# A change to a kernel

A Trainium2 kernel in raw Bass. Each change is traced through the code before it is run; then its result is given, and at the end why.

## The inputs

From the reference program:

~~~python
kernel_name = 'mk_hybrid_d1_jaxref_r8_0b7c15'
~~~

The reference program's inputs, by name, type and shape:

~~~text
L0_attn_a_hidden_states: float32 [8, 512, 128]
L0_attn_a_Wq: float32 [128, 1024]
L0_attn_a_Wk: float32 [128, 1024]
L0_attn_a_Wv: float32 [128, 1024]
L0_attn_a_Wo: float32 [1024, 128]
L0_attn_a_rel_bias_table: float32 [32, 16]
L0_attn_b_Wq: float32 [128, 128]
L0_attn_b_bq: float32 [128]
L0_attn_b_Wk: float32 [128, 128]
L0_attn_b_bk: float32 [128]
L0_attn_b_Wv: float32 [128, 128]
L0_attn_b_bv: float32 [128]
L0_attn_b_dist_emb: float32 [255, 8]
L0_attn_b_Wo: float32 [128, 128]
L0_attn_b_bo: float32 [128]
L0_attn_b_ln_gamma: float32 [128]
L0_attn_b_ln_beta: float32 [128]
L0_ffn_wqkv: float32 [2, 128, 1536]
L0_ffn_q_scale: float32 [2, 64]
L0_ffn_k_scale: float32 [2, 64]
L0_ffn_wo: float32 [2, 512, 128]
L0_ffn_ln_g: float32 [2, 128]
L0_ffn_ln_b: float32 [2, 128]
L0_ffn_w1: float32 [2, 128, 682]
L0_ffn_b1: float32 [2, 682]
L0_ffn_w2: float32 [2, 341, 128]
L0_ffn_b2: float32 [2, 128]
~~~

## The kernel

This version passes the check below. Parts that the changes do not touch are left out, as marked.

~~~python
from contextlib import ExitStack
import numpy as np
import concourse.bass as bass
from concourse import mybir
ALU = mybir.AluOpType
ACT = mybir.ActivationFunctionType
AX = mybir.AxisListType
F32 = mybir.dt.float32
I32 = mybir.dt.int32
P = 128
BATCH, SEQ, DIM = 8, 512, 128
LT = SEQ // P
NT = BATCH * LT
BIG = 3.0e38
# ... lines 15 to 20 left out
HF, DF = 8, 64
# ... lines 22 to 25 left out
HID = 341
CHUNKS = [(0, 128), (128, 128), (256, HID - 256)]
# ... lines 28 to 32 left out
HB, DB = 16, 8
DIST_B = 255
SPLIT_ORDER = ([0, 0, 1, 1, 0, 2], [0, 1, 0, 1, 2, 0])
# ... lines 36 to 46 left out
def program(nc, arg):
# ... lines 48 to 51 left out
    def hold(eng, s, value):
        eng.wait_ge(s, value)
        eng.sem_inc(gate, 1)
# ... lines 55 to 63 left out
    xs = keep("xs", [P, NT, DIM])
    y = keep("y", [P, NT, DIM])
    ident = keep("ident", [P, P])
    ps = stack.enter_context(nc.psum_tensor("ps", [P, 8, 512], F32))
    x_loaded, out_stored = sem("x_loaded"), sem("out_stored")
    ident_ready, phase_done = sem("ident_ready"), sem("phase_done")
    residual_added, gate = sem("residual_added"), sem("gate")
# ... lines 71 to 79 left out
    ln_copied = starting("ln_copied", 2)
    RSQRT_STEPS = 10
    F_BARRIER = [4, 9]
    def add_block(dve, n):
# ... lines 84 to 93 stand in the diff
            nc.vector.scalar_tensor_tensor(t[1], t[0], -0.5, v, ALU.mult, ALU.mult).then_inc(step, 1)
            dve.wait_ge(step, at + 3 + 3 * k)
            nc.vector.scalar_tensor_tensor(out, t[1], 1.5, out, ALU.add, ALU.mult).then_inc(step, 1)
        dve.wait_ge(step, at + RSQRT_STEPS)
    def vector_ln(dve, k, kt=None, src=None, eps=LN_EPS):
        src = xs if src is None else src
        with dve.Fori(0, BATCH // 2) as bb:
            for q in range(2):
# ... lines 102 to 109 left out
                dve.sem_inc(gate, 1)
# ... lines 111 to 113 left out
                at = i * (RSQRT_STEPS + 1)
                nc.vector.tensor_scalar(ln_var[:, q, :], ln_mv[:, q, :, 1], eps, None, ALU.add).then_inc(ln_step, 1)
                dve.wait_ge(ln_step, at + 1)
                rsqrt(dve, ln_rstd[:, q, :], ln_var[:, q, :], [rs_t[:, 0, q, 0:LT], rs_t[:, 1, q, 0:LT]],
                      ln_step, at + 1)
# ... lines 119 to 121 left out
                for j in range(LT):
                    nc.vector.tensor_scalar(ln_rows[:, q, j, :], src[:, b * LT + j, :], ln_mv[:, q, j, 0:1],
                                            ln_rstd[:, q, j:j + 1], ALU.subtract, ALU.mult).then_inc(ln_rows_done, 1)
# ... lines 125 to 130 left out
    def tensor_ln(pe, k, kt):
        with pe.Fori(0, BATCH // 2) as bb:
            for q in range(2):
# ... lines 134 to 136 left out
                for j in range(LT):
                    last = nc.tensor.transpose(ps[:, 6 + q, j * P:(j + 1) * P], ln_rows[:, q, j, :], ident[:, :])
# ... lines 139 to 202 left out
    def sync_attn_a(sp):
        with sp.Fori(0, UNITS_A // 2) as i:
            for q in range(2):
# ... lines 206 to 208 left out
                for n, w in enumerate(("L0_attn_a_Wq", "L0_attn_a_Wk", "L0_attn_a_Wv")):
# ... lines 210 to 221 left out
    def scalar_attn_a_prep(act):
        for c in range(2):
            act.wait_ge(a_dist_filled, c + 1)
            nc.scalar.activation(a_bias[:, c * 512:(c + 1) * 512], ps[0:HA, c, :], ACT.Copy,
                                 scale=-1.0).then_inc(a_dist_moved, 1)
    def tensor_attn_a(pe):
# ... lines 228 to 246 left out
        def scores(u, par, a):
            lt, h = a // 2, a % 2
            if a == 0:
                pe.wait_ge(a_q_moved, u * 2 + 2)
                pe.wait_ge(a_k_moved, u + 1)
            pe.wait_ge(a_biased, u * 8 + a + 15)
            nc.tensor.matmul(ps[:, h, :], a_qT[:, par, h, lt * P:(lt + 1) * P], a_kT[:, par, :], start=True, stop=True).then_inc(a_scored, 1)
        def transpose_probs(u, a):
# ... lines 255 to 257 left out
            for rt in range(LT):
                last = nc.tensor.transpose(ps[:, 2 + r, rt * P:(rt + 1) * P], a_p[:, r, rt * P:(rt + 1) * P],
                                           ident[:, :])
            last.then_inc(a_pT_slot[r].filled, 1)
        def mix_values(u, par, lt):
            if lt == 0:
                pe.wait_ge(a_v_moved, u + 1)
                pe.wait_ge(a_oT_moved, u + 1)
            for h in range(2):
                a_pT_slot[h].wait_moved(pe, u * 4 + lt)
            for rt in range(LT):
                for h in range(2):
                    last = nc.tensor.matmul(ps[64 * h:64 * h + 64, 4 + par, lt * P:(lt + 1) * P],
                                            a_v[:, par, rt, DK * h:DK * h + DK], a_pT[:, lt % 2, h, rt, :],
                                            start=(rt == 0), stop=(rt == LT - 1))
            last.then_inc(a_pv, 1)
        def row_scales(u, par, busy):
# ... lines 275 to 279 left out
            for lt in range(LT):
                for h in range(2):
                    c = lt * 2 + h
                    last = nc.tensor.matmul(ps[64 * h:64 * h + 64, K_BANK, lt * P:(lt + 1) * P],
                                            a_rsum[:, par, c:c + 1].broadcast_to([P, DK]), ident[:, :],
# ... lines 285 to 296 left out
        def step(s, par, first, last):
            if not last:
                project(s + 1, 1 - par, 0 if first else 1)
            for lt in range(LT):
                for h in range(2):
                    transpose_probs(s, lt * 2 + h)
                    if lt < LT - 1:
                        scores(s, par, lt * 2 + 2 + h)
                    elif not last:
                        scores(s + 1, 1 - par, h)
                if lt >= 1:
                    mix_values(s, par, lt - 1)
                elif not first:
                    mix_values(s - 1, 1 - par, LT - 1)
                if lt == 1 and not first:
                    row_scales(s - 1, 1 - par, not last)
# ... lines 313 to 318 left out
        scores(0, 0, 0)
        scores(0, 0, 1)
        a_loop(pe, step)
        mix_values(UNITS_A - 1, 1, LT - 1)
        row_scales(UNITS_A - 1, 1, False)
# ... lines 324 to 327 left out
    def scalar_attn_a(act):
        def move_q(u, par):
            act.wait_ge(a_q_full, u + 1)
            for h in range(2):
                rows = slice(64 * h, 64 * h + 64)
                nc.scalar.activation(a_qT[rows, par, h, :], ps[rows, QV_BANK, :], ACT.Copy,
                                     scale=-1.0).then_inc(a_q_moved, 1)
# ... lines 335 to 343 left out
        def exps(u, par, a):
# ... lines 345 to 347 left out
            nc.scalar.activation(a_p[:, r, :], a_s[:, r, :], ACT.Exp, bias=a_min[:, r:r + 1],
                                 scale=-1.0, accum_out=a_sum[:, par, a:a + 1]).then_inc(a_exped, 1)
        def step(s, par, first, last):
            if not last:
                move_q(s + 1, 1 - par)
            for a in range(8):
# ... lines 354 to 357 left out
                elif not last:
# ... lines 359 to 370 left out
    def vector_attn_a(dve):
# ... lines 372 to 374 left out
        def bias_and_min(u, par, a):
# ... lines 376 to 381 left out
            dve.sem_inc(gate, 1)
            z = TABLE_W - SEQ - lt * P
            nc.vector.tensor_tensor_reduce(out=a_s[:, r, :], in0=ps[:, h, :], in1=a_table[:, par, h, z:z + SEQ],
                                           scale=1.0, scalar=BIG, op0=ALU.add, op1=ALU.min,
                                           accum_out=a_min[:, r:r + 1]).then_inc(a_biased, 1)
        def invert_sums(u, par):
            dve.wait_ge(a_exped, u * 8 + 10)
            nc.vector.reciprocal(a_rsum[:, par, :], a_sum[:, par, :]).then_inc(a_rsum_done, 1)
        def move_out(u, par):
# ... lines 391 to 393 left out
            nc.vector.tensor_tensor(a_oT[:, :], ps[:, 4 + par, :], a_scale[:, :], ALU.mult).then_inc(a_oT_moved, 1)
        def add_to_x(u):
# ... lines 396 to 398 left out
            nc.vector.tensor_tensor(rows, rows, ps[:, QV_BANK, :], ALU.add).then_inc(a_x_added, 1)
        def step(s, par, first, last):
            if not last:
                move_k(s + 1, 1 - par)
            for a in range(8):
                if a < 7:
                    bias_and_min(s, par, a + 1)
                elif not last:
# ... lines 407 to 431 left out
    f_ln = sb("f_ln", [P, 2])
    f_b1 = sb("f_b1", [P, 2, 3])
# ... lines 434 to 438 left out
    f_x = sb("f_x", [P, LT, DIM])
    f_hT = sb("f_hT", [P, SEQ + 1])
    f_sq = sb("f_sq", [P, 2 * INNER])
    f_ss = sb("f_ss", [P, 2, 17])
    f_rn = sb("f_rn", [P, 17])
    f_t = sb("f_t", [P, 2, 17])
# ... lines 445 to 455 left out
    f_sum = sb("f_sum", [P, 2, HF])
    f_rsum = sb("f_rsum", [P, 2, HF])
# ... lines 458 to 460 left out
    f_h2T = sb("f_h2T", [P, SEQ + 1])
    f_st = sb("f_st", [P, 6])
    f_mv = sb("f_mv", [P, 2])
    f_hn = sb("f_hn", [P, DIM])
    f_hnT = sb("f_hnT", [P, DIM])
    f_gelu = sb("f_gelu", [P, 3, P])
    f_hid = sb("f_hid", [P, 3, P])
    f_xb = sb("f_xb", [P, 2, DIM])
# ... lines 469 to 471 left out
    f_x_read = sem("f_x_read")
    f_xT_full, f_xT_moved = sem("f_xT_full"), starting("f_xT_moved", 2)
    f_qk_full, f_squared, f_turned = sem("f_qk_full"), sem("f_squared"), starting("f_turned", 3)
    f_ss_step, f_rsqrt_step, f_rn_ready = starting("f_ss_step", 2), sem("f_rsqrt_step"), sem("f_rn_ready")
# ... lines 476 to 478 left out
    f_scored, f_masked, f_exped = sem("f_scored"), starting("f_masked", 2), starting("f_exped", 4)
    f_pT_full, f_pT_moved, f_pv = starting("f_pT_full", 2), starting("f_pT_moved", 1), starting("f_pv", 4)
    f_inverted, f_scale_full, f_scale_moved = starting("f_inverted", 2), starting("f_scale_full", 2), sem("f_scale_moved")
    f_oT_moved, f_out_full, f_x_mid = starting("f_oT_moved", 1), sem("f_out_full"), sem("f_x_mid")
    f_x2T_full, f_x2T_moved, f_h2_full = sem("f_x2T_full"), starting("f_x2T_moved", 2), sem("f_h2_full")
    f_ln_step, f_hn_ready = sem("f_ln_step"), starting("f_hn_ready", 1)
    f_hnT_full, f_hnT_moved = starting("f_hnT_full", 1), starting("f_hnT_moved", 1)
    f_gate_full, f_value_full, f_gelued, f_hid_ready = (sem("f_gate_full"), sem("f_value_full"), starting("f_gelued", 3),
                                                        starting("f_hid_ready", 3))
    f_ff_full, f_xb_ready, f_y_stored = starting("f_ff_full", 1), sem("f_xb_ready"), starting("f_y_stored", 4)
    SCORES, SCALE, V, VALUE, GATE = 2, 3, 3, 3, 7
    xT, x2T, h2, hnT = (ps[:, 6, n * P:(n + 1) * P] for n in range(4))
    result = ps[:, 7, 3 * P:4 * P]
# ... lines 492 to 517 stand in the diff
            before(l, layer)
            ffn_layer(eng, layer, step)
            if after is not None:
                after(layer)
            barrier(eng, layer + F_BARRIER[call])
# ... lines 523 to 526 left out
    def sync_ffn(sp, call):
# ... lines 528 to 531 left out
        def before(l, layer):
# ... lines 533 to 536 left out
            for c, (at, w) in enumerate(CHUNKS):
                sp.dma_start(f_w2[0:w, c, :], arg["L0_ffn_w2"][l, at:at + w, :]).then_inc(done, 16)
                for half in range(2):
                    sp.dma_start(f_b1[0:w, half, c:c + 1],
                                 arg["L0_ffn_b1"][l, half * HID + at:half * HID + at + w].unsqueeze(1)).then_inc(done, 16)
            sp.dma_start(f_ln[:, 0:1], arg["L0_ffn_ln_g"][l].unsqueeze(1)).then_inc(done, 16)
            sp.dma_start(f_ln[:, 1:2], arg["L0_ffn_ln_b"][l].unsqueeze(1)).then_inc(done, 16)
            sp.dma_start(f_b2[:, :], arg["L0_ffn_b2"][l].unsqueeze(0).broadcast_to([P, DIM])).then_inc(done, 16)
# ... lines 545 to 551 stand in the diff
            hold(sp, f_pv, a.g * 4 + 4)
            sp.dma_start(f_vb[0:WINDOW, 1 - a.par, :], f_v[WINDOW:P, a.par, :]).then_inc(f_vb_loaded[1 - a.par], 16)
        def after(layer):
            for q in range(2):
                hold(sp, f_vb_loaded[q], (layer + 1) * (8 * NT) + 16)
        ffn_layers(sp, call, step, before, after)
    def pool_ffn(pool, call):
        for n, buf in enumerate((f_hT[DIM // 2:P, 0:1], f_h2T[DIM // 2:P, 0:1], f_qT[:, :, :, :], f_kT[:, :, 0:WINDOW],
                                 f_vb[:, :, :], f_pT[:, :, :, :], f_ss[:, 1, :])):
            nc.gpsimd.memset(buf, 1.0 if n == 6 else 0.0).then_inc(f_zeros, 1)
            pool.wait_ge(f_zeros, F_ZEROS * call + n + 1)
        def before(l, layer):
            pool.wait_ge(f_w_loaded, (layer + 1) * (16 * F_LOADS))
            pool.wait_ge(f_const_loaded, 48 * (call + 1))
            for h in range(2):
                swap = slice((1 - h) * 32, (1 - h) * 32 + 32)
                nc.gpsimd.tensor_tensor(f_cs[:, 0, :, :, h * 32:h * 32 + 32], f_angle[:, 0, :, :, h * 32:h * 32 + 32],
                                        f_gain[:, :, h * 32:h * 32 + 32].unsqueeze(1).broadcast_to([P, LT, 2, 32]),
                                        ALU.mult).then_inc(f_tabled, 1)
# ... lines 571 to 590 stand in the diff
                nc.gpsimd.tensor_tensor(f_rot[:, :], f_rc[:, :], f_rs[:, :], ALU.add).then_inc(f_rotated, 1)
                pool.wait_ge(f_rotated, a.g + 2)
                pool.wait_ge(f_rn_ready, a.g + 1)
                pool.wait_ge(f_qkT_full, a.g + 1)
                nc.gpsimd.tensor_tensor(f_qk[:, :].rearrange("p (h d) -> p h d", d=DF),
                                        f_rot[:, :].rearrange("p (h d) -> p h d", d=DF),
                                        f_rn[:, 0:16].unsqueeze(2).broadcast_to([P, 16, DF]),
                                        ALU.mult).then_inc(f_normed, 1)
        ffn_layers(pool, call, step, before)
    def tensor_ffn(pe, call):
        mm = nc.tensor.matmul
        def before(l, layer):
            pe.wait_ge(f_w_loaded, (layer + 1) * (16 * F_LOADS))
            pe.wait_ge(f_zeros, F_ZEROS * (call + 1))
        def scores(b, i):
            if i == 0:
                pe.wait_ge(f_qT_moved, b.g * 2 + 4)
                pe.wait_ge(f_kT_moved, b.g + 2)
            pe.wait_ge(f_masked, b.g * 8 + 2 * i + 2)
            for h in range(2):
                last = mm(ps[:, SCORES, h * KEYS:(h + 1) * KEYS], f_qT[:, h, i, :], f_kT[:, i, b.lt * P:b.lt * P + KEYS],
                          start=True, stop=True)
            last.then_inc(f_scored, 1)
        def transpose_probs(b, i):
            r = i % 2
            pe.wait_ge(f_exped, b.g * 8 + 2 * i + 6)
            pe.wait_ge(f_pT_moved, b.g * 4 + i + 1)
            for h in range(2):
                nc.tensor.transpose(ps[:, 4, h * P:(h + 1) * P], f_p[:, r, h, WINDOW:KEYS], ident[:, :])
                last = nc.tensor.transpose(ps[0:WINDOW, 4, (2 + h) * P:(3 + h) * P], f_p[:, r, h, 0:WINDOW], ident[:, :])
            last.then_inc(f_pT_full, 1)
        def mix_values(b, i):
            if i == 0:
                pe.wait_ge(f_v_moved, b.g + 1)
                pe.wait_ge(f_vb_loaded[b.par], b.g * 8 + (16 if b.par == 0 else 24))
                pe.wait_ge(f_oT_moved, b.g + 1)
            pe.wait_ge(f_pT_moved, b.g * 4 + i + 2)
            for n, vals in enumerate((f_v, f_vb)):
                for h in range(2):
                    c = (2 * i + h) * DF
# ... lines 631 to 694 stand in the diff
                pe.wait_ge(f_kT_moved, a.g + 1)
                h = f_hT[:, a.lt * P:(a.lt + 1) * P]
                mm(ps[:, 0, :], h, f_wqkv[:, 0:INNER], start=True, stop=True)
                mm(ps[:, 1, :], h, f_wqkv[:, INNER:2 * INNER], start=True, stop=True).then_inc(f_qk_full, 1)
            if c is not None:
                pe.wait_ge(f_x2T_moved, c.g * 2 + 4)
                nc.tensor.transpose(h2, f_h2T[:, c.lt * P:(c.lt + 1) * P], ident[:, :]).then_inc(f_h2_full, 1)
            if a is not None:
                if d is not None:
                    pe.wait_ge(f_scale_moved, d.g + 1)
                elif b is not None:
                    pe.wait_ge(f_v_moved, a.g)
                mm(ps[:, V, :], h, f_wqkv[:, 2 * INNER:3 * INNER], start=True, stop=True).then_inc(f_v_full, 1)
            if b is not None:
# ... lines 709 to 728 stand in the diff
                    for i in range(PAIRS_F):
                        last = nc.tensor.transpose(ps[:, k, i * P:(i + 1) * P],
                                                   f_qk[:, k * INNER + i * P:k * INNER + (i + 1) * P], ident[:, :])
# ... lines 732 to 742 stand in the diff
            nc.scalar.activation(out, src, ACT.Copy).then_inc(done, 1)
        def before(l, layer):
            act.wait_ge(f_w_loaded, (layer + 1) * (16 * F_LOADS))
            act.wait_ge(f_zeros, F_ZEROS * (call + 1))
        def exps(b, i):
            r = i % 2
            if i == 0:
                act.wait_ge(f_inverted, b.g + 1)
            act.wait_ge(f_pT_full, b.g * 4 + i + 1)
            for h in range(2):
                act.wait_ge(f_masked, b.g * 8 + 2 * i + h + 3)
                nc.scalar.activation(f_p[:, r, h, :], f_s[:, r, h, :], ACT.Exp, bias=f_min[:, r, h:h + 1], scale=-1.0,
                                     accum_out=f_sum[:, b.par, 2 * i + h:2 * i + h + 1]).then_inc(f_exped, 1)
        def shifted(buf, src, tile, done):
            at, half = tile.lt * P, DIM // 2
            copy(buf[0:half, at:at + P], src[0:half, :], done)
            copy(buf[half:P, at + 1:at + P + 1], src[half:P, :], done)
        def move_probs(b, i):
# ... lines 761 to 777 stand in the diff
                act.wait_ge(f_qk_full, a.g + 1)
                act.wait_ge(f_ss_step, a.g * 2 + 1)
                nc.scalar.activation(f_sq[:, :], ps[:, 0:2, :].rearrange("p b n -> p (b n)"),
                                     ACT.Square).then_inc(f_squared, 1)
# ... lines 782 to 785 left out
                    act.wait_ge(f_vb_loaded[0], a.g * 8 + 8)
                copy(f_v[:, a.par, :], ps[:, V, :], f_v_moved)
            if b is not None:
# ... lines 789 to 803 stand in the diff
            if a is not None:
                act.wait_ge(f_qkT_full, a.g + 2)
# ... lines 806 to 813 stand in the diff
        def before(l, layer):
            dve.wait_ge(f_w_loaded, (layer + 1) * (16 * F_LOADS))
            dve.wait_ge(f_zeros, F_ZEROS * (call + 1))
            dve.wait_ge(f_tabled, (layer + 1) * 4)
        def mask_and_min(b, i):
            r = i % 2
            dve.wait_ge(f_scored, b.g * 4 + i + 1)
            dve.wait_ge(f_exped, b.g * 8 + 2 * i + 2)
            dve.sem_inc(gate, 1)
            for h in range(2):
                nc.vector.tensor_tensor_reduce(out=f_s[:, r, h, :], in0=ps[:, SCORES, h * KEYS:(h + 1) * KEYS],
                                               in1=f_mask[:, 1 if b.lt == 0 else 0, :], scale=1.0, scalar=BIG,
                                               op0=ALU.add, op1=ALU.min, accum_out=f_min[:, r, h:h + 1]
                                               ).then_inc(f_masked, 1)
        def move_probs(b, i):
            dve.wait_ge(f_pT_full, b.g * 4 + i + 3)
            nc.vector.tensor_copy(f_pT[:, i % 2, 0:2, :].rearrange("p h l -> p (h l)"), ps[:, 4, 0:2 * P])
            nc.vector.tensor_copy(f_pT[0:WINDOW, i % 2, 2:4, :].rearrange("p h l -> p (h l)"),
                                  ps[0:WINDOW, 4, 2 * P:4 * P]).then_inc(f_pT_moved, 1)
        qk = ps[:, 0:2, :].rearrange("p b (h d) -> p b h d", d=DF)
        def turn_cos(a):
            dve.wait_ge(f_squared, a.g + 1)
            dve.wait_ge(f_rotated, a.g + 1)
            tt(f_rc[:, :].rearrange("p (b h d) -> p b h d", b=2, d=DF), qk,
               f_cs[:, 0, a.lt, :, :].unsqueeze(2).broadcast_to([P, 2, HF, DF]), ALU.mult).then_inc(f_turned, 1)
        def turn_sin(a):
            out = f_rs[:, :].rearrange("p (b h d) -> p b h d", b=2, d=DF)
            for h in range(2):
                to, src = slice(h * 32, h * 32 + 32), slice((1 - h) * 32, (1 - h) * 32 + 32)
                tt(out[:, :, :, to], qk[:, :, :, src],
                   f_cs[:, 1, a.lt, :, to].unsqueeze(2).broadcast_to([P, 2, HF, 32]), ALU.mult).then_inc(f_turned, 1)
        def sum_squares(a):
            nc.vector.tensor_reduce(f_ss[:, 0, 0:16], f_sq[:, :].rearrange("p (h d) -> p h d", d=DF), AX.X,
                                    ALU.add).then_inc(f_ss_step, 1)
        def clamp_squares(a):
            dve.wait_ge(f_ss_step, a.g * 2 + 3)
            ts(f_ss[:, 1, 0:16], f_ss[:, 0, 0:16], L2_EPS, None, ALU.max).then_inc(f_ss_step, 1)
        def statistics(c):
            at = c.g * 3
            dve.wait_ge(f_h2_full, c.g + 1)
            nc.vector.bn_stats(f_st[:, :], h2).then_inc(f_ln_step, 1)
            dve.wait_ge(f_ln_step, at + 1)
            dve.wait_ge(f_hn_ready, c.g + 1)
            dve.sem_inc(gate, 1)
# ... lines 858 to 864 stand in the diff
            if c is not None:
# ... lines 866 to 875 stand in the diff
                tt(f_oT[:, :], ps[:, 5, :], f_scale[:, :], ALU.mult).then_inc(f_oT_moved, 1)
            if b is not None:
                mask_and_min(b, 0)
            if c is not None:
                statistics(c)
            if a is not None:
                turn_cos(a)
# ... lines 883 to 924 stand in the diff
    UNITS_B = BATCH * HB // QB
    STACK = 6 * DB
    WIN = SEQ + P
    EW = 2 * SEQ
# ... lines 929 to 933 left out
    b_v_all = sb("b_v_all", [P, NT, DIM])
# ... lines 935 to 961 left out
    def sync_b_prep(sp):
# ... lines 963 to 971 left out
        for n, w in enumerate(("L0_attn_b_Wq", "L0_attn_b_Wk", "L0_attn_b_Wv")):
            sp.dma_start(b_w[:, n, :], arg[w]).then_inc(done, 16)
        for n, w in enumerate(("L0_attn_b_bq", "L0_attn_b_bk")):
# ... lines 975 to 992 left out
    def vector_b_prep(dve):
# ... lines 994 to 1000 left out
        chained(nc.vector.tensor_scalar(b_colq[:, :], b_col[:, 0:1], -float(DB) ** -0.5, None, ALU.mult))
        for n in range(2):
            dve.wait_ge(b_e_full, n + 1)
            chained(nc.vector.tensor_scalar(b_e32[:, 0, :], ps[0:STACK, 2 * n:2 * n + 2, :].rearrange("p b n -> p (b n)"),
                                            (1.0, -float(DB) ** -0.5)[n], None, ALU.mult))
# ... lines 1006 to 1009 left out
            chained(nc.vector.tensor_scalar(b_e32[:, 0, :], b_es[:, 0, :], b_pick[:, n, 0:1], None, ALU.mult))
            for k in (1, 2):
                out = b_e[:, n, :] if k == 2 else b_e32[:, 1, :]
                src = b_e32[:, 0, :] if k == 1 else b_e32[:, 1, :]
                chained(nc.vector.scalar_tensor_tensor(out, b_es[:, k, :], b_pick[:, n, k:k + 1], src, ALU.mult, ALU.add))
# ... lines 1015 to 1019 left out
        def step(b, q, i):
            hold(sp, b_v_moved, b + 1)
            sp.dma_start(b_in[:, q, :], b_yT[:, bass.ts(b, SEQ)]).then_inc(b_in_loaded[q], 16)
            hold(sp, b_split, b * 3 + 9)
            for n in range(2):
                sp.dma_start(split_dram[b, n].rearrange("s p t -> p s t"),
                             b_spl[:, q, :, n * SEQ:(n + 1) * SEQ]).then_inc(b_split_stored[q], 16)
# ... lines 1027 to 1031 left out
        def step(b, q, i):
            pe.wait_ge(b_in_loaded[q], i * 16 + 16)
            pe.wait_ge(b_qk_moved, b * 2 + 2)
            pe.wait_ge(b_v_moved, b + 1)
            for n in range(2):
                nc.tensor.matmul(ps[:, 4 * q + n, :], b_w[:, n, :], b_in[:, q, :], start=True, stop=True)
            for rt in range(LT):
                last = nc.tensor.matmul(ps[:, 4 * q + 2, rt * P:(rt + 1) * P], b_in[:, q, rt * P:(rt + 1) * P],
                                        b_w[:, 2, :], start=True, stop=True)
            last.then_inc(b_proj_full, 1)
        b0_loop(pe, step)
    def scalar_b0(act):
        act.wait_ge(b_const_loaded, 16 * B_CONST)
        act.wait_ge(b_e_step, 1)
        def step(b, q, i):
            act.wait_ge(b_proj_full, b + 1)
            act.wait_ge(b_resid, b * 2 + 2)
            nc.scalar.activation(b_qk32[:, q, 0:SEQ], ps[:, 4 * q, :], ACT.Identity, bias=b_colq[:, 0:1],
                                 scale=-float(DB) ** -0.5).then_inc(b_qk_moved, 1)
            nc.scalar.activation(b_qk32[:, q, SEQ:2 * SEQ], ps[:, 4 * q + 1, :], ACT.Identity,
                                 bias=b_col[:, 1:2]).then_inc(b_qk_moved, 1)
# ... lines 1053 to 1060 left out
        def step(b, q, i):
            for k in range(2):
                pool.wait_ge(b_split, b * 3 + 7 + k)
                src = b_qk32[:, q, :] if k == 0 else b_res[:, q, 0, :]
                nc.gpsimd.tensor_tensor(b_res[:, q, k, :], src, b_spl[:, q, k, :], ALU.subtract).then_inc(b_resid, 1)
        b0_loop(pool, step)
    def vector_b0(dve):
        def step(b, q, i):
            dve.wait_ge(b_proj_full, b + 1)
            nc.vector.tensor_tensor(b_v_all[:, bass.ts(b, LT), :], ps[:, 4 * q + 2, :].rearrange("p (t d) -> p t d", t=LT),
                                    b_bv[:, :].unsqueeze(1).broadcast_to([P, LT, DIM]), ALU.add).then_inc(b_v_moved, 1)
        b0_loop(dve, step)
        nc.vector.tensor_tensor(y[:, :, :], y[:, :, :], b_bo[:, :].unsqueeze(1).broadcast_to([P, NT, DIM]),
                                ALU.add).then_inc(b_e_step, 1)
# ... lines 1075 to 1087 left out
    def sync_b1_loads(pool):
        def step(u, q, i):
            hold(pool, b_st_stored[q], i * 32 + 32)
            hold(pool, b_rel_full[0], u * 16 + 16)
            hold(pool, b_rel_full[1], u * 16 + 16)
            for n in range(2):
                for g in range(6):
                    at = (n * 3 + SPLIT_ORDER[n][g]) * (P * SEQ)
                    src = bass.AP(split_dram.tensor, (u // QB) * (6 * P * SEQ) + (u % QB) * (QB * DB * SEQ) + at,
                                  [[SEQ, DB], [DB * SEQ, QB], [1, SEQ]])
                    pool.dma_start(b_st[n][DB * g:DB * g + DB, q, :, :], src).then_inc(b_st_loaded[q], 16)
        unit_loop(pool, step)
    def sync_b1(sp):
        def step(u, q, i):
            hold(sp, b_st_loaded[q], i * 192 + 192)
            for n in range(2):
                sp.dma_start(stack_dram[u, n], b_st[n][:, q, :, :]).then_inc(b_st_stored[q], 16)
            for lt in range(LT):
                for n in range(2):
                    hold(sp, b_rel_moved[n], u * 16 + (lt * QB + QB + 2))
                    dst = bass.AP(rel_dram[n].tensor,
                                  (u // QB) * (LT * HB * P * WIN) + (u % QB) * (QB * P * WIN) + lt * (HB * P * WIN),
                                  [[WIN, P], [P * WIN, QB], [1, WIN]])
                    sp.dma_start(dst, b_stage[n][:, lt % 2, :, :]).then_inc(b_rel_stored[n][lt % 2], 16)
# ... lines 1112 to 1116 left out
    def tensor_b1(pe):
        def step(u, q, i):
            pe.wait_ge(b_st_loaded[q], i * 192 + 192)
            for lt in range(LT):
                at = EW - WIN - lt * P
                for h in range(QB):
                    for n in range(2):
# ... lines 1124 to 1126 left out
                        nc.tensor.matmul(ps[:, bank, :], w, b_e[:, n, at:at + 512], start=True, stop=True)
                        nc.tensor.matmul(ps[:, bank + 1, 0:WIN - 512], w, b_e[:, n, at + 512:at + WIN],
# ... lines 1129 to 1131 left out
        def step(u, q, i):
            for lt in range(LT):
                eng.wait_ge(b_rel_stored[n][lt % 2], u * 32 + (16 * (lt // 2) + 16))
                for h in range(QB):
                    bank = 4 * n + 2 * (h % 2)
                    eng.wait_ge(b_rel_full[n], u * 16 + (lt * QB + h + 33))
                    move(b_stage[n][:, lt % 2, h, :], ps[:, bank:bank + 2, :].rearrange("p b n -> p (b n)")[:, 0:WIN])\
                        .then_inc(b_rel_moved[n], 1)
# ... lines 1140 to 1191 left out
        def step(u, q, i):
            for lt in range(LT):
                hold(sp, c_biased, u * TILES + (QB * lt + 4))
                src = bass.AP(rel_dram[0].tensor, (u // QB) * (LT * HB * P * WIN) + (u % QB) * (QB * P * WIN)
                              + (lt * HB * P * WIN + P - 1), [[WIN - 1, P], [P * WIN, QB], [1, SEQ]])
                sp.dma_start(c_rq[:, lt % 2, :, :], src).then_inc(c_rq_loaded[lt % 2], 16)
        unit_loop(sp, step)
    def tensor_b2(pe):
        def scores(u, q, a):
            lt, h, r = a // QB, a % QB, a % 2
            if a == 0:
                pe.wait_ge(c_loaded[q], (u // 2) * 80 + 80)
            pe.wait_ge(c_biased, u * TILES + (a + 7))
            nc.tensor.matmul(ps[:, r, :], c_st[:, q, 0, h, lt * P:(lt + 1) * P], c_st[:, q, 1, h, :],
                             start=True, stop=False)
            for rt in range(LT):
                last = nc.tensor.matmul(ps[:, r, rt * P:(rt + 1) * P], c_rk[:, q, rt, h, lt * P:(lt + 1) * P],
                                        ident[:, :], start=False, stop=(rt == LT - 1), is_transpose=True)
            last.then_inc(c_scored, 1)
# ... lines 1211 to 1217 left out
        def mix_values(u, q, lt):
            if lt == 0:
                pe.wait_ge(c_v_ready, u * QB + QB)
                pe.wait_ge(c_oT_moved, u + 1)
            for r in range(2):
                c_pT_slot[r].wait_moved(pe, u * 8 + (lt * 2 + 1))
            for rt in range(LT):
                for h in range(QB):
                    last = nc.tensor.matmul(ps[32 * h:32 * h + 32, 4 + q, lt * P:(lt + 1) * P], c_v[:, q, rt, h, :],
                                            c_pT[:, lt % 2, h, rt, :], start=(rt == 0), stop=(rt == LT - 1))
            last.then_inc(c_pv, 1)
        def row_scales(u, q):
            pe.wait_ge(c_inverted, u + 1)
            pe.wait_ge(c_scale_moved, u + 1)
            for lt in range(LT):
                for h in range(QB):
                    a = lt * QB + h
                    last = nc.tensor.matmul(ps[32 * h:32 * h + 32, 6, lt * P:(lt + 1) * P],
                                            c_rsum[:, q, a:a + 1].broadcast_to([P, 32]), ident[:, :],
                                            start=True, stop=True)
            last.then_inc(c_scale_full, 1)
# ... lines 1239 to 1296 left out
    def vector_b2(dve):
        def bias_and_min(u, q, a):
# ... lines 1299 to 1303 left out
            dve.sem_inc(gate, 1)
# ... lines 1305 to 1307 left out
        def invert_sums(u, q):
            dve.wait_ge(c_exped, u * TILES + (TILES + 2))
            nc.vector.reciprocal(c_rsum[:, q, :], c_sum[:, q, :]).then_inc(c_inverted, 1)
        def move_out(u, q):
# ... lines 1312 to 1314 left out
            nc.vector.tensor_tensor(c_oT[:, :], ps[:, 4 + q, :], c_scale[:, :], ALU.mult).then_inc(c_oT_moved, 1)
        def add_to_y(u):
# ... lines 1317 to 1319 left out
            nc.vector.tensor_tensor(rows, rows, ps[:, 7, :], ALU.add).then_inc(c_y_added, 1)
# ... lines 1321 to 1348 left out
    def pool_b3(pool):
        pool.wait_ge(d_loaded, 32)
        def step(b, q, i):
            gain, shift = (d_gain[:, n, :].unsqueeze(1).broadcast_to([P, LT, DIM]) for n in range(2))
            rows = y[:, bass.ts(b, LT), :]
            hold(pool, ln_rows_done, b * LT + (3 * BATCH * LT + 3 * LT))
            nc.gpsimd.tensor_tensor(rows, ln_rows[:, q, :, :], gain, ALU.mult).then_inc(ln_copied, 1)
            hold(pool, ln_copied, b + (3 * BATCH + 3))
            nc.gpsimd.tensor_tensor(rows, rows, shift, ALU.add).then_inc(d_shifted, 1)
# ... lines 1358 to 1388 left out
    def _(pool):
        nc.gpsimd.memset(ident[:, :], 0.0).then_inc(ident_ready, 1)
# ... lines 1391 to 1394 left out
        for s, n in START.items():
            pool.sem_inc(s, n)
# ... lines 1397 to 1456 left out
    def _(dve):
# ... lines 1458 to 1462 left out
        dve.sem_inc(residual_added, 1)
# ... lines 1464 to 1476 left out
        dve.sem_inc(residual_added, 1)
# ... lines 1478 to 1545 left out
~~~

## The check

Each version is built for the chip and then run in the instruction-level simulator with its race detector on. The run must end, and the outputs must be finite and agree with the reference within bounds. A version can fail by a data race, a semaphore race, a deadlock, NaN or inf, wrong values, a read of memory that it has not written, or a refusal by the build. The simulator fills memory that was never written with NaN and refuses most reads of bytes that still belong to an earlier tile.

## Change 1, to the kernel above

~~~diff
--- before.py
+++ after.py
@@ -84,10 +84,12 @@
         flat = "p t d -> p (t d)"
         nc.vector.tensor_tensor(xs[:, :, :].rearrange(flat), xs[:, :, :].rearrange(flat), y[:, :, :].rearrange(flat),
                                 ALU.add).then_inc(residual_added, 1)
-    def rsqrt(dve, out, v, t, step, at):
+    def rsqrt(dve, out, v, t, step, at, meanwhile=None):
         nc.vector.tensor_scalar(out.bitcast(I32), v.bitcast(I32), -0.5, 1597463007.0,
                                 ALU.mult, ALU.add).then_inc(step, 1)
         for k in range(3):
+            if k == 1 and meanwhile is not None:
+                meanwhile()
             dve.wait_ge(step, at + 1 + 3 * k)
             nc.vector.tensor_tensor(t[0], out, out, ALU.mult).then_inc(step, 1)
             dve.wait_ge(step, at + 2 + 3 * k)
@@ -492,26 +494,19 @@
     class Tile:
         def __init__(self, t, layer, lt):
             self.t, self.g, self.lt, self.par, self.layer = t, t + layer * NT, lt, lt % 2, layer
-        def next(self):
-            return Tile(self.t + 1, self.layer, (self.lt + 1) % LT)
-        def is_last(self):
-            return isinstance(self.t, int) and self.t == NT - 1
-    LAGS = {"a": 0, "b": 1, "d": 2, "c": 3}
-    F_PIPE = NT + 3
+    LAGS = {"a": 0, "b": 1, "d": 2, "c": 3, "e": 4}
+    F_ROOTS = NT + 3
     def ffn_layer(eng, layer, step):
-        def run(s, m, kinds="abdc"):
-            step(s + layer * F_PIPE, *(Tile(s - LAGS[k], layer, (m - LAGS[k]) % LT) if k in kinds else None
-                                       for k in "abdc"))
-        run(0, 0, "a")
-        run(1, 1, "ab")
-        run(2, 2, "abd")
+        def run(s, m, kinds="abdce"):
+            step(s + layer * F_ROOTS, *(Tile(s - LAGS[k], layer, (m - LAGS[k]) % LT) if k in kinds else None
+                                       for k in "abdce"))
+        for s in range(4):
+            run(s, s, "abdc"[:s + 1])
         with eng.Fori(0, (NT - 4) // 4) as i:
             for q in range(4):
-                run(i * 4 + 3 + q, 3 + q)
-        run(NT - 1, NT - 1)
-        run(NT, NT, "bdc")
-        run(NT + 1, NT + 1, "dc")
-        run(NT + 2, NT + 2, "c")
+                run(i * 4 + 4 + q, 4 + q)
+        for s in range(4):
+            run(NT + s, NT + s, "bdce"[s:])
     def ffn_layers(eng, call, step, before, after=None):
         with eng.Fori(0, DEPTH) as l:
             layer = l + call * DEPTH
@@ -545,7 +540,7 @@
             for n, name in enumerate(("L0_ffn_q_scale", "L0_ffn_k_scale")):
                 row = arg[name][l].unsqueeze(0)
                 sp.dma_start(f_gain[:, n, :], row.broadcast_to([P, DF])).then_inc(done, 16)
-        def step(n, a, b, d, c):
+        def step(n, a, b, d, c, e):
             if a is None:
                 return
             hold(sp, f_v_moved, a.g + 1)
@@ -571,20 +566,17 @@
                 nc.gpsimd.tensor_tensor(f_cs[:, 1, :, :, h * 32:h * 32 + 32], f_angle[:, 1, :, :, h * 32:h * 32 + 32],
                                         f_gain[:, :, swap].unsqueeze(1).broadcast_to([P, LT, 2, 32]),
                                         ALU.mult).then_inc(f_tabled, 1)
-            load_x(Tile(0, layer, 0))
-        def load_x(a):
-            nc.gpsimd.tensor_copy(f_x[:, a.lt, :], y[:, a.t, :]).then_inc(f_x_read, 1)
-        def step(n, a, b, d, c):
+        def step(n, a, b, d, c, e):
+            if a is not None:
+                if e is not None:
+                    pool.wait_ge(f_x2T_full, e.g + 1)
+                    pool.wait_ge(f_xb_ready, e.g + 1)
+                    pool.sem_inc(gate, 1)
+                nc.gpsimd.tensor_copy(f_x[:, a.lt, :], y[:, a.t, :]).then_inc(f_x_read, 1)
             if c is not None:
                 pool.wait_ge(f_x_mid, c.g + 1)
                 pool.wait_ge(f_y_stored, c.g + 3)
                 nc.gpsimd.tensor_tensor(f_xb[:, c.par, :], f_x[:, c.lt, :], f_b2[:, :], ALU.add).then_inc(f_xb_ready, 1)
-            if a is not None and not a.is_last():
-                if c is not None:
-                    pool.wait_ge(f_x2T_full, c.g + 1)
-                    pool.wait_ge(f_xb_ready, c.g + 1)
-                    pool.sem_inc(gate, 1)
-                load_x(a.next())
             if a is not None:
                 pool.wait_ge(f_turned, a.g * 3 + 6)
                 pool.wait_ge(f_normed, a.g + 1)
@@ -631,64 +623,71 @@
                     last = mm(ps[64 * h:64 * h + 64, 5, i * P:(i + 1) * P], vals[:, b.par, c:c + DF],
                               f_pT[:, i % 2, 2 * n + h, :], start=(n == 0), stop=(n == 1))
             last.then_inc(f_pv, 1)
-        def row_scales(a, d, c):
+        def row_scales(a, d, e):
             pe.wait_ge(f_inverted, d.g + 3)
-            if c is not None:
-                pe.wait_ge(f_hid_ready, c.g * 3 + 3)
+            if e is not None:
+                pe.wait_ge(f_hid_ready, e.g * 3 + 3)
             else:
                 pe.wait_ge(f_v_moved, a.g)
             for i in range(HF):
                 last = mm(ps[64 * (i % 2):64 * (i % 2) + 64, SCALE, (i // 2) * P:(i // 2 + 1) * P],
                           f_rsum[:, d.par, i:i + 1].broadcast_to([P, DF]), ident[:, :], start=True, stop=True)
             last.then_inc(f_scale_full, 1)
-        def join_heads(d, c):
+        def join_heads(d, c, e):
             pe.wait_ge(f_oT_moved, d.g + 2)
-            if c is not None:
-                pe.wait_ge(f_y_stored, c.g + 4)
+            if e is not None:
+                pe.wait_ge(f_y_stored, e.g + 4)
+            elif c is not None:
+                pe.wait_ge(f_x_mid, d.g)
             for i in range(PAIRS_F):
                 last = mm(result, f_oT[:, i * P:(i + 1) * P], f_wo[:, i, :], start=(i == 0), stop=(i == PAIRS_F - 1))
             last.then_inc(f_out_full, 1)
-        def mlp_up(a, d, c):
-            pe.wait_ge(f_hnT_moved, c.g + 2)
+        def mlp_up(a, d, e):
+            pe.wait_ge(f_hnT_moved, e.g + 2)
             if d is not None:
                 pe.wait_ge(f_x_mid, d.g + 1)
             else:
-                pe.wait_ge(f_y_stored, c.g + 4)
+                pe.wait_ge(f_y_stored, e.g + 4)
             if a is not None:
                 pe.wait_ge(f_v_moved, a.g + 1)
             elif d is not None:
                 pe.wait_ge(f_scale_moved, d.g + 1)
             else:
-                pe.wait_ge(f_hid_ready, c.g * 3 + 3)
+                pe.wait_ge(f_hid_ready, e.g * 3 + 3)
             for half, full in ((1, f_gate_full), (0, f_value_full)):
                 for n, (at, w) in enumerate(CHUNKS):
                     last = mm(ps[0:w, GATE if half else VALUE, n * P:(n + 1) * P],
                               f_w1[:, half * HID + at:half * HID + at + w], f_hnT[:, :], start=True, stop=True)
                 last.then_inc(full, 1)
-        def mlp_down(c):
-            pe.wait_ge(f_hid_ready, c.g * 3 + 6)
+        def mlp_down(e):
+            pe.wait_ge(f_hid_ready, e.g * 3 + 6)
             for n, (at, w) in enumerate(CHUNKS):
                 last = mm(result, f_hid[0:w, n, :], f_w2[0:w, n, :], start=(n == 0), stop=(n == 2))
             last.then_inc(f_ff_full, 1)
-        def step(n, a, b, d, c):
+        def step(n, a, b, d, c, e):
             if a is not None:
                 pe.wait_ge(f_x_read, a.g + 1)
-                if c is not None:
-                    pe.wait_ge(f_hnT_moved, c.g + 1)
+                if e is not None:
+                    pe.wait_ge(f_hn_ready, e.g + 2)
                 elif b is not None:
                     pe.wait_ge(f_xT_moved, a.g * 2 + 2)
                 nc.tensor.transpose(xT, f_x[:, a.lt, :], ident[:, :]).then_inc(f_xT_full, 1)
             if d is not None:
-                row_scales(a, d, c)
+                row_scales(a, d, e)
+            if e is not None:
+                pe.wait_ge(f_hn_ready, e.g + 2)
+                if a is not None:
+                    pe.wait_ge(f_xT_moved, a.g * 2 + 4)
+                nc.tensor.transpose(hnT, f_hn[:, :], ident[:, :]).then_inc(f_hnT_full, 1)
+            if b is not None:
+                scores(b, 0)
             if c is not None:
                 pe.wait_ge(f_x_mid, c.g + 1)
-                if a is not None:
+                if e is not None:
+                    pe.wait_ge(f_hnT_moved, e.g + 2)
+                else:
                     pe.wait_ge(f_xT_moved, a.g * 2 + 4)
-                else:
-                    pe.wait_ge(f_hnT_moved, c.g + 1)
                 nc.tensor.transpose(x2T, f_x[:, c.lt, :], ident[:, :]).then_inc(f_x2T_full, 1)
-            if b is not None:
-                scores(b, 0)
             if a is not None:
                 pe.wait_ge(f_xT_moved, a.g * 2 + 4)
                 pe.wait_ge(f_qT_moved, a.g * 2 + 2)
@@ -709,20 +708,18 @@
                 transpose_probs(b, 0)
                 scores(b, 1)
             if d is not None:
-                join_heads(d, c)
+                join_heads(d, c, e)
             if b is not None:
                 mix_values(b, 0)
                 transpose_probs(b, 1)
                 scores(b, 2)
-            if c is not None:
-                pe.wait_ge(f_hn_ready, c.g + 2)
-                nc.tensor.transpose(hnT, f_hn[:, :], ident[:, :]).then_inc(f_hnT_full, 1)
+            if e is not None:
+                mlp_up(a, d, e)
             if b is not None:
                 transpose_probs(b, 2)
+                mix_values(b, 1)
                 scores(b, 3)
-                mix_values(b, 1)
-            if c is not None:
-                mlp_up(a, d, c)
+                mix_values(b, 2)
             if a is not None:
                 pe.wait_ge(f_normed, a.g + 2)
                 for k in range(2):
@@ -732,11 +729,9 @@
                 last.then_inc(f_qkT_full, 1)
             if b is not None:
                 transpose_probs(b, 3)
-                mix_values(b, 2)
-            if c is not None:
-                mlp_down(c)
-            if b is not None:
                 mix_values(b, 3)
+            if e is not None:
+                mlp_down(e)
         ffn_layers(pe, call, step, before)
     def scalar_ffn(act, call):
         def copy(out, src, done):
@@ -761,17 +756,21 @@
             act.wait_ge(f_pT_full, b.g * 4 + i + 3)
             nc.scalar.activation(f_pT[:, i % 2, 0:2, :].rearrange("p h l -> p (h l)"), ps[:, 4, 0:2 * P], ACT.Copy)
             copy(f_pT[0:WINDOW, i % 2, 2:4, :].rearrange("p h l -> p (h l)"), ps[0:WINDOW, 4, 2 * P:4 * P], f_pT_moved)
-        def step(n, a, b, d, c):
+        def step(n, a, b, d, c, e):
             if a is not None:
                 act.wait_ge(f_xT_full, a.g + 1)
                 shifted(f_hT, xT, a, f_xT_moved)
-            if c is not None:
-                act.wait_ge(f_x2T_full, c.g + 1)
-                shifted(f_h2T, x2T, c, f_x2T_moved)
             if d is not None:
                 act.wait_ge(f_scale_full, d.g + 3)
                 act.wait_ge(f_oT_moved, d.g + 1)
                 copy(f_scale[:, :], ps[:, SCALE, :], f_scale_moved)
+            if e is not None:
+                act.wait_ge(f_hnT_full, e.g + 2)
+                nc.scalar.activation(f_hnT[:, :], hnT, ACT.Identity, bias=f_ln[:, 1:2],
+                                     scale=f_ln[:, 0:1]).then_inc(f_hnT_moved, 1)
+            if c is not None:
+                act.wait_ge(f_x2T_full, c.g + 1)
+                shifted(f_h2T, x2T, c, f_x2T_moved)
             if b is not None:
                 exps(b, 0)
             if a is not None:
@@ -789,15 +788,10 @@
                 exps(b, 1)
                 move_probs(b, 1)
                 exps(b, 2)
-            if c is not None:
-                act.wait_ge(f_hnT_full, c.g + 2)
-                nc.scalar.activation(f_hnT[:, :], hnT, ACT.Identity, bias=f_ln[:, 1:2],
-                                     scale=f_ln[:, 0:1]).then_inc(f_hnT_moved, 1)
-            if b is not None:
                 exps(b, 3)
-            if c is not None:
-                act.wait_ge(f_gate_full, c.g + 1)
-                act.wait_ge(f_hid_ready, c.g * 3 + 3)
+            if e is not None:
+                act.wait_ge(f_gate_full, e.g + 1)
+                act.wait_ge(f_hid_ready, e.g * 3 + 3)
                 for k, (at, w) in enumerate(CHUNKS):
                     nc.scalar.activation(f_gelu[0:w, k, :], ps[0:w, GATE, k * P:(k + 1) * P], ACT.Gelu,
                                          bias=f_b1[0:w, 1, k:k + 1]).then_inc(f_gelued, 1)
@@ -806,8 +800,6 @@
                 for h in range(2):
                     rows = slice(64 * h, 64 * h + 64)
                     copy(f_qT[rows, h, :, :].rearrange("p i l -> p (i l)"), ps[rows, 0, :], f_qT_moved)
-            if b is not None:
-                move_probs(b, 3)
         ffn_layers(act, call, step, before)
     def vector_ffn(dve, call):
         tt, ts, stt = nc.vector.tensor_tensor, nc.vector.tensor_scalar, nc.vector.scalar_tensor_tensor
@@ -858,7 +850,7 @@
             nc.vector.bn_aggr(f_mv[:, :], f_st[:, :]).then_inc(f_ln_step, 1)
             dve.wait_ge(f_ln_step, at + 2)
             ts(f_ss[:, 1, 16:17], f_mv[:, 1:2], LN_EPS, None, ALU.add).then_inc(f_ln_step, 1)
-        def inverse_roots(n, a, c):
+        def inverse_roots(n, a, c, meanwhile):
             if a is not None:
                 dve.wait_ge(f_ss_step, a.g * 2 + 4)
                 dve.wait_ge(f_normed, a.g + 1)
@@ -866,10 +858,11 @@
                 dve.wait_ge(f_ln_step, c.g * 3 + 3)
                 if a is None:
                     dve.wait_ge(f_normed, c.layer * NT + (NT + 1))
-            rsqrt(dve, f_rn[:, :], f_ss[:, 1, :], [f_t[:, 0, :], f_t[:, 1, :]], f_rsqrt_step, n * RSQRT_STEPS)
+            rsqrt(dve, f_rn[:, :], f_ss[:, 1, :], [f_t[:, 0, :], f_t[:, 1, :]], f_rsqrt_step, n * RSQRT_STEPS,
+                  meanwhile)
             if a is not None:
                 dve.sem_inc(f_rn_ready, 1)
-        def step(n, a, b, d, c):
+        def step(n, a, b, d, c, e):
             if d is not None:
                 dve.wait_ge(f_scale_moved, d.g + 1)
                 dve.wait_ge(f_pv, d.g * 4 + 8)
@@ -883,42 +876,42 @@
             if b is not None:
                 move_probs(b, 0)
                 mask_and_min(b, 1)
-            if a is not None:
-                turn_sin(a)
-                sum_squares(a)
             if d is not None:
                 dve.wait_ge(f_out_full, d.g + 1)
                 tt(f_x[:, d.lt, :], f_x[:, d.lt, :], result, ALU.add).then_inc(f_x_mid, 1)
             if a is not None:
+                sum_squares(a)
+                turn_sin(a)
                 clamp_squares(a)
-            if b is not None:
+            if a is not None or c is not None:
+                inverse_roots(n, a, c, (lambda: mask_and_min(b, 2)) if b is not None else None)
+            elif b is not None:
                 mask_and_min(b, 2)
-            if a is not None or c is not None:
-                inverse_roots(n, a, c)
             if c is not None:
                 dve.wait_ge(f_hnT_full, c.g + 1)
                 ts(f_hn[:, :], h2, f_mv[:, 0:1], f_rn[:, 16:17], ALU.subtract, ALU.mult).then_inc(f_hn_ready, 1)
             if b is not None:
+                move_probs(b, 2)
                 mask_and_min(b, 3)
-                move_probs(b, 2)
-                dve.wait_ge(f_exped, b.g * 8 + 12)
-                dve.wait_ge(f_scale_full, b.g + 1)
-                nc.vector.reciprocal(f_rsum[:, b.par, :], f_sum[:, b.par, :]).then_inc(f_inverted, 1)
-            if c is not None:
-                dve.wait_ge(f_value_full, c.g + 1)
-                dve.wait_ge(f_ff_full, c.g + 1)
-                for k, (at, w) in enumerate(CHUNKS):
-                    dve.wait_ge(f_gelued, c.g * 3 + k + 4)
-                    stt(f_hid[0:w, k, :], ps[0:w, VALUE, k * P:(k + 1) * P], f_b1[0:w, 0, k:k + 1], f_gelu[0:w, k, :],
-                        ALU.add, ALU.mult).then_inc(f_hid_ready, 1)
             if a is not None:
                 dve.wait_ge(f_qkT_full, a.g + 2)
                 nc.vector.tensor_copy(f_kT[:, :, WINDOW + a.lt * P:WINDOW + (a.lt + 1) * P],
                                       ps[:, 1, :].rearrange("p (i l) -> p i l", l=P)).then_inc(f_kT_moved, 1)
-            if c is not None:
-                dve.wait_ge(f_ff_full, c.g + 2)
-                dve.wait_ge(f_xb_ready, c.g + 1)
-                tt(y[:, c.t, :], result, f_xb[:, c.par, :], ALU.add).then_inc(f_y_stored, 1)
+            if b is not None:
+                move_probs(b, 3)
+                dve.wait_ge(f_exped, b.g * 8 + 12)
+                dve.wait_ge(f_scale_full, b.g + 1)
+                nc.vector.reciprocal(f_rsum[:, b.par, :], f_sum[:, b.par, :]).then_inc(f_inverted, 1)
+            if e is not None:
+                dve.wait_ge(f_value_full, e.g + 1)
+                dve.wait_ge(f_ff_full, e.g + 1)
+                for k, (at, w) in enumerate(CHUNKS):
+                    dve.wait_ge(f_gelued, e.g * 3 + k + 4)
+                    stt(f_hid[0:w, k, :], ps[0:w, VALUE, k * P:(k + 1) * P], f_b1[0:w, 0, k:k + 1], f_gelu[0:w, k, :],
+                        ALU.add, ALU.mult).then_inc(f_hid_ready, 1)
+                dve.wait_ge(f_ff_full, e.g + 2)
+                dve.wait_ge(f_xb_ready, e.g + 1)
+                tt(y[:, e.t, :], result, f_xb[:, e.par, :], ALU.add).then_inc(f_y_stored, 1)
         ffn_layers(dve, call, step, before)
     phase.close()
     QB = 4
~~~

### Trace

1. Hunks in order.
- `rsqrt` gains `meanwhile`, called at k == 1.
- `LAGS` gains "e": 4. `F_PIPE` becomes `F_ROOTS` = NT+3. Warm-up, loop and drain are rewritten, and `Tile.next`/`is_last` go.
- sync: `step` signature only.
- Pool: the `f_x` load moves from one tile ahead into step a, gated by e's `f_x2T_full` and `f_xb_ready`.
- PE: the MLP (hnT, `mlp_up`, `mlp_down`) moves from c to e; waits on banks 3, 6 and 7 change; `mix_values` is reordered.
- ACT: the `f_hnT` move comes early for e, gelu is for e, and `move_probs(b, 3)` is removed.
- DVE: `turn_sin`/`sum_squares` swap, x_mid comes earlier, `mask_and_min(b, 2)` goes into `rsqrt`, `move_probs(b, 3)` is added, and the `f_hid` and `y` writes belong to e.

2. Step counts, NT = 32. `"abdc"[:s + 1]` gives a, ab, abd, abdc for s = 0..3. The loop runs seven trips of four: 4..31. The drain gives bdce, dce, ce, e at 32..35. Each kind therefore visits 32 tiles. Roots run where a or c exists: s = 0..34, which is 35 = NT+3, so `n * RSQRT_STEPS` stays dense across layers, and s = 35 runs none. `m` is congruent to s modulo 4, so `lt` is right.

3. Pool's `f_x`, four slots: does a at s overwrite a slot still in use? The slot's owner is e = s-4. Its last readers are the x2T transpose and the `f_xb` add, both at s-1. The waits `f_x2T_full, e.g + 1` and `f_xb_ready, e.g + 1` name exactly those, and x2T itself waited for x_mid, which covers DVE's write. For s = 0..3 the slot belongs to the previous layer, with `barrier` between; its body is left out and unchanged. PE reads after `f_x_read, a.g + 1`. `f_xb` has two slots: the writer of tile c waits `f_y_stored, c.g + 3`, start 4, so c-2 has been stored.

4. Bank 6 (xT, x2T, h2, hnT).
- A PE write must not meet an ACT or DVE read anywhere in the bank, as the Trainium skill's PSUM page warns.
- Middle step s = 10: xT(10) waits `f_hn_ready, e.g + 2`, so hn of tile 6, made at step 9, is finished: the last DVE read of h2.
- hnT(6) waits `f_xT_moved, a.g * 2 + 4`, ACT's two copies of tile 10.
- x2T(7) waits `f_hnT_moved, e.g + 2`. h2(7) waits `f_x2T_moved, c.g * 2 + 4`. Each access is chained to the one before.
- Edges: s = 3 has no e, so x2T waits on xT_moved; s = 4 has e = 0, and hn(0) was made at s = 3; at s = 32..35 hnT's first wait covers h2. The order is closed.

5. Bank 3 (SCALE, V, VALUE).
- At s = 10, row_scales waits `f_hid_ready, e.g * 3 + 3`, tile 5's hid. V waits scale_moved. `mlp_up` waits `f_v_moved, a.g + 1`. DVE's hid follows.
- The awkward step is s = 4: e.g*3+3 is met by the start value, while the last user of the bank is V(3), read by ACT at s = 3. Is that read ordered before PE's row_scales? At s = 3 ACT issues the `f_v` copy before `exps(b, 1)`. PE's `transpose_probs(b, 1)` waited for that exps' `f_exped`. The skill's PSUM page calls ScalarE's queue strict FIFO, and semaphore updates fire on completion, so the earlier copy is finished.
- Drain: s = 32 and 33 use scale_moved; 34 and 35 use hid_ready of the previous tile.

6. Bank 7 (GATE, result). `join_heads` waits `f_y_stored, e.g + 4`: e-1 has been stored. At s = 4 that is trivial, but x2T(c = 1) earlier in the step waited `f_x_mid, c.g + 1`, the only reader since s = 3. At s = 3 the new `elif` waits x_mid of tile 0. `mlp_up` waits x_mid(d), or y_stored once d is gone. `mlp_down` waits for all three hid pieces, each behind gelu, so ACT has left the bank.

7. Does giving `move_probs(b, 3)` to DVE break `f_pT` or the counts?
- Each move increments `f_pT_moved` once: DVE 0, ACT 1, DVE 2, DVE 3. `transpose_probs(i)` waits for move i-1 (`b.g * 4 + i + 1`, start 1), so no two can overlap, whichever engine they run on.
- Slot reuse: move 2 writes slot 0 after tp(2), which PE issues after mix(0); move 3 writes slot 1 after tp(3), issued after mix(1); the next tile's move 0 comes after mix(3). Matmuls finish in program order by the skill.
- The waits for `mix_values(b, 2)`, count `b.g * 4 + 4`, need moves 0..2.

8. Cycle search at s = 10.
- PE: xT, scale, hnT, scores0, x2T, QK, h2, V, tp0, scores1, join, mix0, tp1, scores2, mlp_up, tp2, mix1, scores3, mix2, qk transposes, tp3, mix3, down.
- DVE: oT, mask0, statistics, cos, move0, mask1, x_mid, squares, sin, clamp, roots around mask2, hn, move2, mask3, kT, move3, reciprocal, hid, y.
- ACT: xT, scale, hnT, x2T, exps0, square, V, exps1, move1, exps2, exps3, gelu, qT.
- `mlp_up` needs x_mid, which needs join and mask1: both precede it. mask2 needs scores2, ahead of mlp_up. tp2 needs exps2, behind mask2. scores3 needs mask2. mix2 needs move2, which needs tp2 and hn; hn's `f_hnT_full, c.g + 1` is hnT(6), early in PE.
- kT needs the qk transposes, which need Pool's normed, which needs the roots. tp3 needs exps3, hence mask3, hence scores3. `mlp_down` needs hid, after gelu, which comes after exps3. No arrow turns back.

9. `meanwhile` lies before `wait_ge(step, at + 4)`. The mask touches `f_s`, `f_min` and bank 2, none of them `f_t`, `f_rn` or `f_ss`. The vector_ln call omits the argument and gets None. When neither root nor b exists nothing runs; for b without a, at s = 32, c exists, so mask2 still happens once.

10. Swap of `sum_squares` and `turn_sin`: the wait `f_squared` stands in turn_cos, before both, as does `f_rotated`. Clamp waits `a.g * 2 + 3`, its own sum. Single `f_hn`: rewritten only after hnT(e). Single `f_hnT`: hnT at s follows mlp_up of s-1 on PE. `f_mv` is guarded by `f_hn_ready, c.g + 1`.

11. Buffers kept for b: qT is overwritten after `f_qkT_full`, which PE issues after scores3. `f_rsum` by parity waits `f_scale_full, b.g + 1`, start 2, so tile b-2 is done. ACT's wait before the `f_v` copy is partly in left-out lines 782 to 785; PE still ends each tile with mix3, so no change there shows.

12. Weighing: no fault is found. The riskiest new access is PE's row_scales into bank 3 at the first step with e, closed by `pe.wait_ge(f_exped, b.g * 8 + 2 * i + 6)` behind the in-order `f_v` copy. What doubt remains lies in unseen barrier lines and in the strictness of the race detector. The forecast is a pass.

Verdict before the run: it passes the check (chance of passing: 88 in 100).

### Result

The version passed the check.

## Why change 1 passed

A near version deadlocked:

~~~text
DeadlockException: Deadlock detected!
simulate(): machine quiescent with 26 timeline(s) still parked — deadlock:
  core 0 I-10889: parked on SemWait { wait: SyncWait { sync_type: semaphore, id: 157, ant_name: Some("f_rsqrt_step"), wait_mode: sem_ge_reg, wait_value: None, wait_reg: Some("DVE_tmp_10886") }, receive_overhead_ns: 7 }
  core 0 I-1175: parked on SemWait { wait: SyncWait { sync_type: semaphore, id: 158, ant_name: Some("f_rn_ready"), wait_mode: sem_ge_reg, wait_value: None, wait_reg: Some("Pool_tmp_1167") }, receive_overhead_ns: 8 }
[cut]
~~~

From that version to this one:

~~~diff
--- before.py
+++ after.py
@@ -496,8 +496,8 @@
             self.t, self.g, self.lt, self.par, self.layer = t, t + layer * NT, lt, lt % 2, layer
     LAGS = {"a": 0, "b": 1, "d": 2, "c": 3, "e": 4}
-    F_PIPE = NT + 4
+    F_ROOTS = NT + 3
     def ffn_layer(eng, layer, step):
         def run(s, m, kinds="abdce"):
-            step(s + layer * F_PIPE, *(Tile(s - LAGS[k], layer, (m - LAGS[k]) % LT) if k in kinds else None
+            step(s + layer * F_ROOTS, *(Tile(s - LAGS[k], layer, (m - LAGS[k]) % LT) if k in kinds else None
                                        for k in "abdce"))
         for s in range(4):
~~~

The easiest place to break is the base passed to `rsqrt`: `n * RSQRT_STEPS`, where n is `s + layer * F_ROOTS`. Each `rsqrt` increments `f_rsqrt_step` ten times (one seed, three per round). DVE calls it only under `if a is not None or c is not None`. With a at s = 0..31 and c at s = 3..34, that is 35 of the 36 steps; s = 35 carries e alone. `F_ROOTS = NT + 3` = 35 therefore makes each layer's base equal the increments already made.

The near version multiplied by `F_PIPE = NT + 4` = 36. At layer 1, s = 0, the base is 360 after 350 increments. The seed makes 351, while `dve.wait_ge(step, at + 1 + 3 * k)` asks for 361. DVE parks, which fits the parked `f_rsqrt_step` wait. `dve.sem_inc(f_rn_ready, 1)` is then never reached, so Pool's `f_rn_ready` wait parks too. The message prints neither count nor layer, so layer 1 is the code's arithmetic.

The rule comes from the code: the per-layer stride must count the steps that increment, not all steps run.

The trace in hindsight. The forecast was right. Step 2 decided it: roots at s = 0..34 give 35 = NT+3, none at s = 35, so the base "stays dense across layers". The near run confirms that a stride of 36 parks. Recounted: row_scales at s = 10 waits for 21, three at start plus six tiles of three, so tile 5; mix 2 needs three moves past the start of one; the `f_scale_full` wait covers b-2. Step 12 ranked bank 3 as the riskiest access and did not return to the root count, the place the near version broke. Step 3 rested on the left-out barrier body and step 11 partly on left-out lines; the pass settles both for the simulator only. Chip behaviour: not run.

To carry over. When a pipeline gains a stage whose extra drain step skips a semaphore-counted routine, recount the steps that really increment, and test the first wait of the second layer against that stride.
